# Tidying of the attention score matmul loop and of the vector-engine wait in the S4 convolution loop

A Trainium2 kernel in raw Bass, reviewed for correctness before it was run.

## The reference

~~~python
import numpy as np
import jax
import jax.numpy as jnp
def _softmax(x, axis=-1):
    return jax.nn.softmax(x, axis=axis)
def _gelu(x):
    return jax.nn.gelu(x, approximate=True)
def _silu(x):
    return jax.nn.silu(x)
def _sigmoid(x):
    return jax.nn.sigmoid(x)
def _layernorm(x, axis=-1, eps=1e-05):
    m = jnp.mean(x, axis=axis, keepdims=True)
    v = jnp.var(x, axis=axis, keepdims=True)
    return (x - m) / jnp.sqrt(v + eps)
def _scatter_add(tgt, idx, src, axis=0):
    return tgt.at[idx].add(src)
def _segment_sum(src, seg, n):
    return jax.ops.segment_sum(src, seg, n)
kernel_name = 'mk_hybrid_d1_jaxref_r4_97bbbd'
def setup_inputs(seed: int=0):
    np.random.seed(seed)
    _w = jnp.asarray
    def _L0_attn_a_setup():
        import jax, jax.numpy as jnp
        import numpy as np
        B, L, D = (2, 512, 256)
        H = 16
        HD = D // H
        WINDOW = 64
        def _window_mask(seq_len, window_size, dtype):
            half = window_size // 2
            i = jnp.arange(seq_len)[:, None]
            j = jnp.arange(seq_len)[None, :]
            allowed = jnp.abs(i - j) <= half
            return jnp.where(allowed, jnp.zeros((), dtype), jnp.asarray(-jnp.inf, dtype))
        key = jax.random.key(seed)
        k1, k2, k3 = jax.random.split(key, 3)
        s = 0.02
        return {'x': jax.random.normal(k1, (B, L, D), dtype=jnp.float32), 'w_qkv': jax.random.normal(k2, (D, 3 * D), dtype=jnp.float32) * s, 'b_qkv': jnp.zeros((3 * D,), dtype=jnp.float32), 'w_out': jax.random.normal(k3, (D, D), dtype=jnp.float32) * s, 'b_out': jnp.zeros((D,), dtype=jnp.float32)}
    _L0_attn_a_in = _L0_attn_a_setup()
    def _L0_attn_b_setup():
        import jax, jax.numpy as jnp
        import numpy as np
        B, L, H, N = (16, 256, 256, 64)
        def _s4_block(x, log_dt, A_real_log, A_imag, C_real, C_imag, D, W_out, b_out):
            Lq = x.shape[1]
            dt = jnp.exp(log_dt)
            A = -jnp.exp(A_real_log) + 1j * A_imag
            C = C_real + 1j * C_imag
            dtA = dt[:, None] * A
            coef = C * (jnp.exp(dtA) - 1.0) / A
            vand = jnp.exp(dtA[:, :, None] * jnp.arange(Lq, dtype=jnp.float32))
            kern = 2.0 * jnp.einsum('hn,hnl->hl', coef, vand).real
            n = 2 * Lq
            k_f = jnp.fft.rfft(kern, n=n)
            u_f = jnp.fft.rfft(x, n=n, axis=1)
            y = jnp.fft.irfft(u_f * k_f.T[None], n=n, axis=1)[:, :Lq, :]
            y = jax.nn.gelu(y + x * D)
            z = y @ W_out + b_out
            a, g = jnp.split(z, 2, axis=-1)
            return a * jax.nn.sigmoid(g)
        key = jax.random.key(seed)
        k = jax.random.split(key, 8)
        x = jax.random.normal(k[0], (B, L, H), dtype=jnp.float32)
        log_dt = np.log(0.001) + jax.random.uniform(k[1], (H,), dtype=jnp.float32) * (np.log(0.1) - np.log(0.001))
        A_real_log = jnp.log(0.5 * jnp.ones((H, N), dtype=jnp.float32))
        A_imag = jnp.pi * jnp.broadcast_to(jnp.arange(N, dtype=jnp.float32), (H, N))
        C_real = jax.random.normal(k[2], (H, N), dtype=jnp.float32) * 0.5 ** 0.5
        C_imag = jax.random.normal(k[3], (H, N), dtype=jnp.float32) * 0.5 ** 0.5
        D = jax.random.normal(k[4], (H,), dtype=jnp.float32)
        W_out = jax.random.normal(k[5], (H, 2 * H), dtype=jnp.float32) / np.sqrt(H)
        b_out = jnp.zeros((2 * H,), dtype=jnp.float32)
        return dict(x=x, log_dt=log_dt, A_real_log=A_real_log, A_imag=A_imag, C_real=C_real, C_imag=C_imag, D=D, W_out=W_out, b_out=b_out)
    _L0_attn_b_in = _L0_attn_b_setup()
    def _L0_ffn_setup():
        import jax, jax.numpy as jnp
        import numpy as np
        BLOCK = 16
        _GRID = jnp.array([0.0, 0.5, 1.0, 1.5, 2.0, 3.0, 4.0, 6.0], dtype=jnp.float32)
        _MID = jnp.array([0.25, 0.75, 1.25, 1.75, 2.5, 3.5, 5.0], dtype=jnp.float32)
        def fp4_quant_dequant(x):
            shape = x.shape
            xb = x.reshape(shape[:-1] + (shape[-1] // BLOCK, BLOCK))
            scale = jnp.max(jnp.abs(xb), axis=-1, keepdims=True) / 6.0
            scale = jnp.maximum(scale, jnp.float32(1e-12))
            xn = xb / scale
            idx = jnp.searchsorted(_MID, jnp.abs(xn))
            q = _GRID[idx] * jnp.sign(xn) * scale
            return q.reshape(shape)
        def fp4_linear(x, w):
            xq = fp4_quant_dequant(x)
            wq = fp4_quant_dequant(w)
            return jnp.einsum('bsk,nk->bsn', xq, wq)
        key = jax.random.key(seed)
        k1, k2, k3, k4 = jax.random.split(key, 4)
        H, I = (256, 704)
        x = jax.random.normal(k1, (4, 1024, H), dtype=jnp.float32)
        w_gate = jax.random.normal(k2, (I, H), dtype=jnp.float32) * 0.02
        w_up = jax.random.normal(k3, (I, H), dtype=jnp.float32) * 0.02
        w_down = jax.random.normal(k4, (H, I), dtype=jnp.float32) * 0.02
        return {'x': x, 'w_gate': w_gate, 'w_up': w_up, 'w_down': w_down}
    _L0_ffn_in = _L0_ffn_setup()
    _d = {'L0_attn_a_x': _L0_attn_a_in['x'], 'L0_attn_a_w_qkv': _L0_attn_a_in['w_qkv'], 'L0_attn_a_b_qkv': _L0_attn_a_in['b_qkv'], 'L0_attn_a_w_out': _L0_attn_a_in['w_out'], 'L0_attn_a_b_out': _L0_attn_a_in['b_out'], 'L0_attn_b_log_dt': _L0_attn_b_in['log_dt'], 'L0_attn_b_A_real_log': _L0_attn_b_in['A_real_log'], 'L0_attn_b_A_imag': _L0_attn_b_in['A_imag'], 'L0_attn_b_C_real': _L0_attn_b_in['C_real'], 'L0_attn_b_C_imag': _L0_attn_b_in['C_imag'], 'L0_attn_b_D': _L0_attn_b_in['D'], 'L0_attn_b_W_out': _L0_attn_b_in['W_out'], 'L0_attn_b_b_out': _L0_attn_b_in['b_out'], 'L0_ffn_w_gate': _L0_ffn_in['w_gate'], 'L0_ffn_w_up': _L0_ffn_in['w_up'], 'L0_ffn_w_down': _L0_ffn_in['w_down']}
    _x0 = _d['L0_attn_a_x']
    _d['L0_attn_a_x'] = jax.random.normal(jax.random.fold_in(jax.random.key(seed), 1), (4, 1024, 256), dtype=_x0.dtype)
    del _x0
    return _d
def reference(L0_attn_a_x, L0_attn_a_w_qkv, L0_attn_a_b_qkv, L0_attn_a_w_out, L0_attn_a_b_out, L0_attn_b_log_dt, L0_attn_b_A_real_log, L0_attn_b_A_imag, L0_attn_b_C_real, L0_attn_b_C_imag, L0_attn_b_D, L0_attn_b_W_out, L0_attn_b_b_out, L0_ffn_w_gate, L0_ffn_w_up, L0_ffn_w_down):
    def _L0_attn_a_ref(x, w_qkv, b_qkv, w_out, b_out):
        import jax, jax.numpy as jnp
        import numpy as np
        B, L, D = (2, 512, 256)
        H = 16
        HD = D // H
        WINDOW = 64
        def _window_mask(seq_len, window_size, dtype):
            half = window_size // 2
            i = jnp.arange(seq_len)[:, None]
            j = jnp.arange(seq_len)[None, :]
            allowed = jnp.abs(i - j) <= half
            return jnp.where(allowed, jnp.zeros((), dtype), jnp.asarray(-jnp.inf, dtype))
        b, l, d = x.shape
        qkv = x @ w_qkv + b_qkv
        qkv = qkv.reshape(b, l, 3, H, HD)
        q = jnp.transpose(qkv[:, :, 0], (0, 2, 1, 3))
        k = jnp.transpose(qkv[:, :, 1], (0, 2, 1, 3))
        v = jnp.transpose(qkv[:, :, 2], (0, 2, 1, 3))
        scale = 1.0 / np.sqrt(HD)
        scores = jnp.einsum('bhqd,bhkd->bhqk', q, k) * scale
        scores = scores + _window_mask(l, WINDOW, scores.dtype)[None, None]
        attn = jax.nn.softmax(scores, axis=-1)
        out = jnp.einsum('bhqk,bhkd->bhqd', attn, v)
        out = jnp.transpose(out, (0, 2, 1, 3)).reshape(b, l, d)
        return out @ w_out + b_out
    def _L0_attn_b_ref(x, log_dt, A_real_log, A_imag, C_real, C_imag, D, W_out, b_out):
        import jax, jax.numpy as jnp
        import numpy as np
        B, L, H, N = (16, 256, 256, 64)
        def _s4_block(x, log_dt, A_real_log, A_imag, C_real, C_imag, D, W_out, b_out):
            Lq = x.shape[1]
            dt = jnp.exp(log_dt)
            A = -jnp.exp(A_real_log) + 1j * A_imag
            C = C_real + 1j * C_imag
            dtA = dt[:, None] * A
            coef = C * (jnp.exp(dtA) - 1.0) / A
            vand = jnp.exp(dtA[:, :, None] * jnp.arange(Lq, dtype=jnp.float32))
            kern = 2.0 * jnp.einsum('hn,hnl->hl', coef, vand).real
            n = 2 * Lq
            k_f = jnp.fft.rfft(kern, n=n)
            u_f = jnp.fft.rfft(x, n=n, axis=1)
            y = jnp.fft.irfft(u_f * k_f.T[None], n=n, axis=1)[:, :Lq, :]
            y = jax.nn.gelu(y + x * D)
            z = y @ W_out + b_out
            a, g = jnp.split(z, 2, axis=-1)
            return a * jax.nn.sigmoid(g)
        return _s4_block(x, log_dt, A_real_log, A_imag, C_real, C_imag, D, W_out, b_out)
    def _L0_ffn_ref(x, w_gate, w_up, w_down):
        import jax, jax.numpy as jnp
        import numpy as np
        BLOCK = 16
        _GRID = jnp.array([0.0, 0.5, 1.0, 1.5, 2.0, 3.0, 4.0, 6.0], dtype=jnp.float32)
        _MID = jnp.array([0.25, 0.75, 1.25, 1.75, 2.5, 3.5, 5.0], dtype=jnp.float32)
        def fp4_quant_dequant(x):
            shape = x.shape
            xb = x.reshape(shape[:-1] + (shape[-1] // BLOCK, BLOCK))
            scale = jnp.max(jnp.abs(xb), axis=-1, keepdims=True) / 6.0
            scale = jnp.maximum(scale, jnp.float32(1e-12))
            xn = xb / scale
            idx = jnp.searchsorted(_MID, jnp.abs(xn))
            q = _GRID[idx] * jnp.sign(xn) * scale
            return q.reshape(shape)
        def fp4_linear(x, w):
            xq = fp4_quant_dequant(x)
            wq = fp4_quant_dequant(w)
            return jnp.einsum('bsk,nk->bsn', xq, wq)
        gate = fp4_linear(x, w_gate)
        y = fp4_linear(x, w_up)
        h = jax.nn.silu(gate) * y
        return fp4_linear(h, w_down)
    x = L0_attn_a_x
    x = x + _L0_attn_a_ref(_layernorm(x, axis=-1), L0_attn_a_w_qkv, L0_attn_a_b_qkv, L0_attn_a_w_out, L0_attn_a_b_out)
    x = x + _L0_ffn_ref(_layernorm(x, axis=-1), L0_ffn_w_gate, L0_ffn_w_up, L0_ffn_w_down)
    x = x + _L0_attn_b_ref(_layernorm(x, axis=-1), L0_attn_b_log_dt, L0_attn_b_A_real_log, L0_attn_b_A_imag, L0_attn_b_C_real, L0_attn_b_C_imag, L0_attn_b_D, L0_attn_b_W_out, L0_attn_b_b_out)
    x = x + _L0_ffn_ref(_layernorm(x, axis=-1), L0_ffn_w_gate, L0_ffn_w_up, L0_ffn_w_down)
    return x
_drawn_inputs = setup_inputs
def setup_inputs(seed=0):
    import zlib
    import numpy as np
    out = dict(_drawn_inputs(seed))
    spreads = {'L0_attn_a_b_qkv': (0.0, 0.1),
     'L0_attn_a_b_out': (0.0, 0.1),
     'L0_attn_b_A_real_log': (-0.6931471824645996, 0.2),
     'L0_attn_b_b_out': (0.0, 0.1)}
    factors = {'L0_attn_a_w_qkv': 3.796}
    for name, (base, spread) in spreads.items():
        noise = np.random.default_rng([zlib.crc32(name.encode()), seed]).standard_normal(out[name].shape)
        drawn = base * np.exp(spread * noise) if base else spread * noise
        out[name] = jnp.asarray(drawn.astype(out[name].dtype))
    for name, factor in factors.items():
        out[name] = (out[name] * factor).astype(out[name].dtype)
    return out
~~~

## The kernel before

This version passed the check below.

Parts that the change does not touch are left out, as marked.

~~~python
from contextlib import ExitStack
import numpy as np
import concourse.bass as bass
from concourse import mybir
F32 = mybir.dt.float32
BF16 = mybir.dt.bfloat16
I32 = mybir.dt.int32
ALU = mybir.AluOpType
ACT = mybir.ActivationFunctionType
AX = mybir.AxisListType
P = 128
BATCH, SEQ, D = 4, 1024, 256
DT = D // P
TPB = SEQ // P
NT = BATCH * TPB
HEADS, HD = 16, 16
HALF_WINDOW = 32
QW = 32
KW = QW + 2 * HALF_WINDOW
HEAD_AT = list(range(0, HEADS, 2)) + list(range(1, HEADS, 2))
WPT = P // QW
VC = HD + 1
FF = 704
FFT = -(-FF // P)
BLOCK = 16
MODES = 64
CH = 64
CPT = P // CH
NCHUNK = SEQ // CH
LA, LB = 32, 32
TAIL = P + CH - CH
ROW = SEQ + P
TW = SEQ + CH
EPS = 1e-5
NEG = -1e30
TWO22 = float(2 ** 22)
TIE = 1.0 - 2.0 ** -22
MAGIC = 1.5 * 2 ** 23
# ... lines 39 to 64 left out
def hybrid_block_kernel(nc, a, out):
    pe, act, dve, pool, sp = nc.tensor, nc.scalar, nc.vector, nc.gpsimd, nc.sync
    ctx = ExitStack()
    with ctx:
        def sb(name, shape, dt, where=ctx):
            return where.enter_context(nc.sbuf_tensor(name, shape, dt))
        def line(name, step=1):
            return Line(ctx.enter_context(nc.semaphore(name)), step)
        def dram(name, shape, dt):
            return nc.dram_tensor(name, shape, dt, kind="Internal").ap()
        waits = Waits()
        need = waits.need
        PE, DV, AC, PO = line("pe_done"), line("dve_done"), line("act_done"), line("pool_done")
# ... lines 78 to 86 left out
        banks = ctx.enter_context(nc.psum_tensor("banks", [P, 8, 512], F32))
# ... lines 88 to 97 left out
        identb = sb("identb", [P, P], BF16)
        wmask = sb("wmask", [P, 3, KW], BF16)
        zeros = sb("zeros", [P, 512], F32)
        mhalf = sb("mhalf", [P, 1], F32)
# ... lines 102 to 118 left out
        for v in range(3):
            for g in range(WPT):
                rows = wmask[QW * g:QW * (g + 1), v, :]
                need(pool, m_id)
                m_id = PO.mark(pool.affine_select(out=rows, in_=rows, compare_op=ALU.is_ge, fill=NEG, base=0,
                                                  pattern=[[1, KW]], channel_multiplier=-1))
                need(pool, m_id)
                m_id = PO.mark(pool.affine_select(out=rows, in_=rows, compare_op=ALU.is_ge, fill=NEG,
                                                  base=2 * HALF_WINDOW, pattern=[[-1, KW]], channel_multiplier=1))
        need(pool, m_id)
        m_id = PO.mark(pool.memset(wmask[0:QW, 0, 0:HALF_WINDOW], NEG))
        m_const = PO.mark(pool.memset(wmask[P - QW:P, 2, KW - HALF_WINDOW:KW], NEG))
        xin = a["x"].rearrange("b (t p) d -> p (b t) d", p=P)
        xout = out.rearrange("b (t p) d -> p (b t) d", p=P)
# ... lines 133 to 147 left out
        def matmul3(o, lhs, rhs, start, stop):
            pe.matmul(o, lhs[0], rhs[0], start=start, stop=False)
            pe.matmul(o, lhs[0], rhs[1], start=False, stop=False)
            return pe.matmul(o, lhs[1], rhs[0], start=False, stop=stop)
        def norm(dst, src, slot, src_mark, free):
            need(dve, src_mark)
# ... lines 154 to 165 left out
        def fp4(src, nb, work, src_mark, rows=P):
# ... lines 167 to 170 left out
            need(dve, src_mark, *work["free"])
            m = DV.mark(dve.tensor_reduce(s[0:rows, 0:nb], blk(src), AX.X, ALU.max, apply_absolute_value=True))
            yield
            need(dve, m)
# ... lines 175 to 190 left out
            m = DV.mark(dve.scalar_tensor_tensor(out=flat(work["q"]), in0=flat(work["mag"]), scalar=1.5 * TWO22,
                                                 in1=flat(work["t"]), op0=ALU.max, op1=ALU.subtract, reverse1=True))
            need(pool, m, m_s)
            m = PO.mark(pool.tensor_tensor(blk(work["q"]), blk(work["q"]), wide(s), ALU.mult))
# ... lines 195 to 205 left out
        with ExitStack() as own:
# ... lines 207 to 237 left out
            def weight_rows(k):
# ... lines 239 to 247 left out
                for c in range(nk):
                    kk = min(P, cols - c * P)
                    mt = pe.transpose(banks[0:kk, 4 * i + c // 4, (c % 4) * P:(c % 4) * P + rows],
                                      work[i]["q"][0:rows, c * P:c * P + kk], ident[0:rows, 0:rows])
                mt = PE.mark(mt)
                raw_free[i] = [box[-1]]
                work[i]["free"] = [mt]
                yield
                parts = []
                for c in range(nk):
                    kk = min(P, cols - c * P)
                    src = banks[0:kk, 4 * i + c // 4, (c % 4) * P:(c % 4) * P + rows]
                    dst = [wdn[0:kk, v, c, r * P:r * P + rows] if kind == 2 else
                           wgu[0:kk, v, c, kind, r * P:r * P + rows] for v in range(2)]
                    parts.append((dst, src))
# ... lines 263 to 271 left out
        def attention(own, start):
            xn = [sb(f"at_xn{i}", [P, D], F32, own) for i in range(2)]
            xT = [sb(f"at_xT{i}", [P, 2, DT, P], BF16, own) for i in range(2)]
            qk = sb("qk_hilo", [P, 2, 2, DT, 2, SEQ // 2], BF16, own)
            Q = sb("q_stack", [P, 2, HEADS // 2, SEQ], BF16, own)
            K = sb("k_stack", [P, 2, HEADS // 2, SEQ + 2 * HALF_WINDOW], BF16, own)
            vt = [sb(f"v_tok{i}", [P, HEADS, VC], F32, own) for i in range(2)]
            vw = [sb(f"v_win{i}", [KW, WPT, HEADS * VC], F32, own) for i in range(2)]
            pr = [sb(f"probs{i}", [P, HEADS, KW], F32, own) for i in range(2)]
            pT = sb("probsT", [KW, HEADS, P], F32, own)
            mx = [sb(f"rowmax{i}", [P, HEADS], F32, own) for i in range(2)]
            rs = sb("rowsum", [P, HEADS], F32, own)
            oh = sb("heads_out", [P, HEADS, HD], F32, own)
            oT = sb("heads_outT", [P, 2, DT, P], BF16, own)
            need(pool, *start)
            for b in range(2):
                for e in (0, SEQ + HALF_WINDOW):
                    mk = PO.mark(pool.memset(K[:, b, :, e:e + HALF_WINDOW], 0.0))
            for i in range(2):
                mk = PO.mark(pool.memset(vt[i][:], 1.0))
            m_pad = [mk]
            m_edge = []
            for b in range(BATCH):
                for e in (0, SEQ + HALF_WINDOW):
                    m_edge.append(dma(sp, v_rows[b, e:e + HALF_WINDOW, :], zeros[0:HALF_WINDOW, 0:HEADS * VC],
                                      m_zero))
            st = dict(xn=[[], []], xT=[[], []], b0=[], b1=[], vt=[[], []], qk=[[], []], stack=[[], []],
                      vw=[[], []], pr=[[], []], b25=[], pT=[], b6=[], b7=[], oh=[], oT=[])
            m_v = [None] * NT
            m_stack = [None] * (2 * BATCH)
            def project(n):
                i = n % 2
                slot, pos = (n // 4) % 2, (n % 4) * P
                box = []
                yield from result(norm(xn[i][:], x[:, n, :], i, x_mark[n], st["xn"][i]), box)
                need(pe, box[-1], *wall, *st["b0"])
                for c in range(DT):
                    mt = pe.transpose(banks[:, 0, c * P:(c + 1) * P], xn[i][:, c * P:(c + 1) * P], ident[:])
                mt = PE.mark(mt)
                st["xn"][i] = [mt]
                yield
                src = banks[:, 0, 0:D].rearrange("p (c t) -> p c t", c=DT)
                ms = split((xT[i][:, 0], xT[i][:, 1]), src, D, mt, st["xT"][i])
                yield
                need(pe, *ms, *st["b1"])
                first = True
                for w in range(2 * DT):
                    o = banks[:, 1, w * P:(w + 1) * P]
                    pe.matmul(o, bias3[:, B_QKV + w * P:B_QKV + (w + 1) * P], ones3[:], start=first, stop=False,
                              skip_group_check=True)
                    first = False
                    for c in range(DT):
                        for lv, rv in ((0, 0), (0, 1), (1, 0)):
                            mm = pe.matmul(o, wqkv[:, lv, c, w * P:(w + 1) * P], xT[i][:, rv, c], start=False,
                                           stop=(c == DT - 1 and lv == 1), skip_group_check=True)
                m_qk = PE.mark(mm)
                yield
                o = banks[:, 0, D:2 * D]
                pe.matmul(o, ones3[:], bias3[:, B_QKV + 2 * D:B_QKV + 3 * D], start=True, stop=False)
                for c in range(DT):
                    mm = matmul3(o, (xT[i][:, 0, c], xT[i][:, 1, c]),
                                 (wqkv[:, 0, c, 2 * D:3 * D], wqkv[:, 1, c, 2 * D:3 * D]), False, c == DT - 1)
                m_vp = PE.mark(mm)
                st["xT"][i] = [m_vp]
                src = banks[:, 1, :].rearrange("p (w c t) -> p w c t", w=2, c=DT)
                dst = [qk[:, slot, :, :, v, pos:pos + P] for v in range(2)]
                ms = split(dst, src, 4 * P, m_qk, st["qk"][slot] if n % 4 == 0 else [])
                st["b1"] = list(ms)
                yield
                need(act, m_vp, *m_pad, *st["vt"][i])
                m = AC.mark(act.activation(vt[i][:, :, 0:HD], banks[:, 0, D:2 * D].rearrange("p (h d) -> p h d", h=HEADS),
                                           ACT.Copy))
                st["b0"] = [m, ms[0], ms[1]]
                b, t = n // TPB, n % TPB
                r0 = HALF_WINDOW + t * P
                m_v[n] = dma(sp, v_rows[b, r0:r0 + P, :], vt[i][:].rearrange("p h c -> p (h c)"), m)
                st["vt"][i] = [m_v[n]]
                yield
                if n % 4 == 3:
                    half = n // 4
                    rows = []
                    for w in range(2):
                        for c in range(DT):
                            for v in range(2):
                                dst = qk_rows[slot, w, v, 8 * c:8 * c + 8].rearrange("h d t -> (h d) t")
                                rows.append(dma(sp, dst, qk[:, slot, w, c, v, :], *ms,
                                                *(st["stack"][slot] if st["stack"][slot] else [])))
                    st["qk"][slot] = rows
                    bb, c0 = b % 2, (half % 2) * (SEQ // 2)
                    done = []
                    for w, (dst, off) in enumerate(((Q, 0), (K, HALF_WINDOW))):
                        for par in range(2):
                            for r, v in enumerate(((0, 1, 0), (0, 0, 1))[w]):
                                src = qk_rows[slot, w, v].rearrange("(s e) d t -> e d s t", e=2)[par]
                                p0 = 64 * par + 16 * r
                                done.append(dma(sp, dst[p0:p0 + 16, bb, :, off + c0:off + c0 + SEQ // 2], src,
                                                *rows, *att_done.get(n - 8, []), *m_pad))
                    st["stack"][slot] = done
                    m_stack[half] = done
            att_done = {}
            def attend(n):
                i = n % 2
                b, t = n // TPB, n % TPB
                bb = b % 2
                halves = [2 * b + t // 4] + ([2 * b + 1] if t == 3 else [])
                near = [m_v[n]] + ([m_v[n + 1]] if t < TPB - 1 else []) + ([m_v[n - 1]] if t else [])
                src = v_rows[b]
                src = bass.AP(tensor=src.tensor, offset=src.offset + t * P * HEADS * VC,
                              ap=[[HEADS * VC, KW], [QW * HEADS * VC, WPT], [1, HEADS * VC]])
                m_vw = dma(sp, vw[i][:], src, *near, *m_edge, *st["vw"][i])
                need(pe, *[m for h in halves for m in m_stack[h]], *st["b25"], m_const)
                for g4 in range(4):
                    bank = banks[:, 2 + g4, 0:4 * KW]
                    var = [0 if t == 0 else 1, 1, 1, 2 if t == TPB - 1 else 1]
                    kind = 0 if t == 0 else 2 if t == TPB - 1 else 1
                    pe.matmul(bank.rearrange("p (h k) -> p h k", h=4), identb[:],
                              wmask[:, kind, :].unsqueeze(1).to_broadcast([P, 4, KW]), start=True, stop=False,
                              skip_group_check=True)
                for g4, hh in ((g, h) for g in (0, 1) for h in range(8)):
                    g4, hh = (g4, hh // 2) if hh % 2 == 0 else (g4 + 2, hh // 2)
                    if True:
                        h = HEAD_AT[4 * g4 + hh]
                        p0 = 64 * (h % 2)
                        for g in range(WPT):
                            q0 = t * P + g * QW
                            mm = pe.matmul(banks[g * QW:(g + 1) * QW, 2 + g4, hh * KW:(hh + 1) * KW],
                                           Q[p0:p0 + 48, bb, h // 2, q0:q0 + QW],
                                           K[p0:p0 + 48, bb, h // 2, q0:q0 + KW], start=False, stop=True,
                                           skip_group_check=True)
                m_s = PE.mark(mm)
                yield
                sc = banks[:, 2:6, 0:4 * KW].rearrange("p g (h k) -> p g h k", h=4)
                need(dve, m_s)
                m = DV.mark(dve.tensor_reduce(mx[i][:].rearrange("p (g h) -> p g h", g=4), sc, AX.X, ALU.max))
                yield
                need(dve, m, *st["pr"][i])
                ms = []
                for g4 in range(4):
                    m = DV.mark(dve.tensor_tensor(pr[i][:, 4 * g4:4 * g4 + 4, :], sc[:, g4],
                                                  mx[i][:, 4 * g4:4 * g4 + 4].unsqueeze(2).to_broadcast([P, 4, KW]),
                                                  ALU.subtract))
                    need(act, m)
                    ms.append(AC.mark(act.activation(pr[i][:, 4 * g4:4 * g4 + 4, :], pr[i][:, 4 * g4:4 * g4 + 4, :],
                                                     ACT.Exp, scale=float(HD) ** -0.5)))
                    yield
                m_sub = m
                need(pe, m_sub)
                m_t = []
                for g4 in range(4):
                    need(pe, ms[g4])
                    for hh in range(4):
                        mm = pe.transpose(banks[0:KW, 2 + g4, hh * P:(hh + 1) * P], pr[i][:, 4 * g4 + hh, :], ident[:])
                    m_t.append(PE.mark(mm))
                st["pr"][i] = [m_t[-1]]
                yield
                ev = []
                for g4 in range(4):
                    need(act, m_t[g4], *st["pT"])
                    ev.append(AC.mark(act.activation(pT[:, 4 * g4:4 * g4 + 4, :],
                                                     banks[0:KW, 2 + g4, :].rearrange("p (h t) -> p h t", h=4), ACT.Copy)))
                    yield
                st["b25"] = [ev[-1]]
                need(pe, m_vw, *st["b6"])
                first = True
                for j, h in enumerate(HEAD_AT):
                    need(pe, ev[j // 4])
                    for g in range(WPT):
                        mm = pe.matmul(banks[g * QW:(g + 1) * QW, 6, h * VC:(h + 1) * VC],
                                       pT[:, j, g * QW:(g + 1) * QW], vw[i][:, g, h * VC:(h + 1) * VC],
                                       start=(j == 0), stop=True, skip_group_check=True)
                m_o = PE.mark(mm)
                st["pT"], st["vw"][i] = [m_o], [m_o]
                yield
                o = banks[:, 6, 0:HEADS * VC].rearrange("p (h c) -> p h c", h=HEADS)
                need(dve, m_o)
                m = DV.mark(dve.reciprocal(rs[:].unsqueeze(2), o[:, :, HD:VC]))
                yield
                need(dve, m, *st["oh"])
                m = DV.mark(dve.tensor_tensor(oh[:], o[:, :, 0:HD], rs[:].unsqueeze(2).to_broadcast([P, HEADS, HD]),
                                              ALU.mult))
                st["b6"] = [m]
                yield
                need(pe, m, *st["b7"])
                ohf = oh[:].rearrange("p h d -> p (h d)")
                for c in range(DT):
                    mm = pe.transpose(banks[:, 7, c * P:(c + 1) * P], ohf[:, c * P:(c + 1) * P], ident[:])
                m = PE.mark(mm)
                st["oh"] = [m]
                yield
                ms = split((oT[:, 0], oT[:, 1]), banks[:, 7, 0:D].rearrange("p (c t) -> p c t", c=DT), D, m, st["oT"])
                yield
                need(pe, *ms)
                pe.matmul(banks[:, 7, D:2 * D], ones3[:], bias3[:, B_OUT:B_OUT + D], start=True, stop=False)
                for c in range(DT):
                    mm = matmul3(banks[:, 7, D:2 * D], (oT[:, 0, c], oT[:, 1, c]), (wout[:, 0, c], wout[:, 1, c]),
                                 False, c == DT - 1)
                m = PE.mark(mm)
                st["oT"] = [m]
                yield
                need(dve, m, x_mark[n])
                x_mark[n] = DV.mark(dve.tensor_tensor(x[:, n, :], banks[:, 7, D:2 * D], x[:, n, :], ALU.add))
                st["b7"] = [x_mark[n]]
                att_done[n] = [m_s, x_mark[n]]
            for n in range(TPB):
                yield from project(n)
            for n in range(NT):
                ahead = project(n + TPB) if n + TPB < NT else None
                yield from both(attend(n), ahead)
        def both(*tracks):
            tracks = [t for t in tracks if t is not None]
            while tracks:
                for t in list(tracks):
                    try:
                        next(t)
                    except StopIteration:
                        tracks.remove(t)
                yield
        def feed_forward(own, tag, start, store):
            xn = [sb(f"{tag}_xn{i}", [P, D], F32, own) for i in range(2)]
            xw = [fp4_work(own, f"{tag}_x{i}", D) for i in range(2)]
            hw = [fp4_work(own, f"{tag}_h{i}", FF) for i in range(2)]
            xT = [sb(f"{tag}_xT{i}", [P, 2, DT, P], BF16, own) for i in range(2)]
            gate = [sb(f"{tag}_gate{i}", [P, FF], F32, own) for i in range(2)]
            h = [sb(f"{tag}_hid{i}", [P, FF], F32, own) for i in range(2)]
            hT = [sb(f"{tag}_hT{i}", [P, 2, FFT, P], BF16, own) for i in range(2)]
            need(pe, *start)
            need(act, *start)
            need(dve, *start)
            need(pool, *start)
            half = FF // 2
            st = dict(xn=[[], []], xT=[[], []], b03=[], b4=[], b5=[], b67=[], gate=[[], []], h=[[], []], hT=[[], []])
            m_xT = [None] * NT
            m_hq = [None] * NT
            tail = FF - (FFT - 1) * P
            def quantise_x(n):
                i = n % 2
                box = []
                yield from result(norm(xn[i][:], x[:, n, :], i, x_mark[n], st["xn"][i]), box)
                yield from result(fp4(xn[i], D // BLOCK, xw[i], box[-1]), box)
                st["xn"][i] = [box[-1]]
                need(pe, box[-1], *st["b4"], m_const)
                for c in range(DT):
                    mm = pe.transpose(banks[:, 4, c * P:(c + 1) * P], xw[i]["q"][:, c * P:(c + 1) * P], ident[:])
                m = PE.mark(mm)
                xw[i]["free"] = [m]
                yield
# ... lines 518 to 521 left out
            def hidden(n):
                i = n % 2
                need(pe, *m_xT[n], *st["b03"])
                for w in range(2):
                    for hf in range(2):
                        for c in range(DT):
                            mm = matmul3(banks[:, 2 * w + hf, 0:half], (xT[i][:, 0, c], xT[i][:, 1, c]),
                                         [wgu[:, v, c, w, hf * half:(hf + 1) * half] for v in range(2)],
                                         c == 0, c == DT - 1)
                    m = PE.mark(mm)
                    if w == 0:
                        m_g = m
# ... lines 534 to 549 left out
            def down(n):
                i = n % 2
                need(pe, m_hq[n], *st["b67"])
                for c in range(FFT):
                    kk = P if c < FFT - 1 else tail
                    mm = pe.transpose(banks[0:kk, 6 + c // 4, (c % 4) * P:(c % 4 + 1) * P],
                                      hw[i]["q"][:, c * P:c * P + kk], ident[:])
                m = PE.mark(mm)
                hw[i]["free"] = [m]
                yield
# ... lines 560 to 567 left out
                for c in range(FFT):
                    kk = P if c < FFT - 1 else tail
                    mm = matmul3(banks[:, 5, 0:D], [hT[i][0:kk, v, c] for v in range(2)],
                                 [wdn[0:kk, v, c] for v in range(2)], c == 0, c == FFT - 1)
                m = PE.mark(mm)
                st["hT"][i] = [m]
                yield
# ... lines 575 to 579 left out
            for s in range(NT + 2):
                yield from both(hidden(s - 1) if 1 <= s <= NT else None,
                                down(s - 2) if s >= 2 else None,
                                quantise_x(s) if s < NT else None)
        def kernels(own, start):
            HC = 32
            N = HC * LB
# ... lines 587 to 602 left out
            TWO_PI = 6.283184
# ... lines 604 to 614 left out
            for k in range(4):
                for t in range(DT):
                    mm = pe.transpose(banks[:, k // 2, (k % 2) * D + t * P:(k % 2) * D + (t + 1) * P],
                                      par[:, k, t].rearrange("p a n -> p (a n)"), ident[:])
            m = PE.mark(mm)
            need(dve, m)
            m = DV.mark(dve.tensor_copy(pn[:].rearrange("p k d -> p (k d)"), banks[:, 0:2, :].rearrange("p a b -> p (a b)")))
# ... lines 622 to 675 left out
            def sine(dst, turns, kk, phase, phase_rad, free):
# ... lines 677 to 680 left out
                need(act, chain[0])
                bias = 0.0 if phase_rad is None else phase_rad
                return AC.mark(act.activation(dst, kk, ACT.Sin, bias=bias, scale=-TWO_PI))
            m = sine(s["er"][:], s["f"][:], s["t1"][:], ph[:, 0:1], ph[:, 1:2], [])
# ... lines 685 to 726 left out
            for c in range(D // HC):
# ... lines 728 to 739 left out
                tt(v3(big["a"]), by_h(s["f32"]), by_b, ALU.mult)
                m = sine(big["cos"][:], big["a"][:], big["k"][:], ph[:, 0:1], ph[:, 1:2], [])
                yield
                m2 = sine(big["sin"][:], big["a"][:], big["k"][:], 0.0, None, [m])
                tt(v3(big["mag"]), by_h(s["dre32"]), by_b, ALU.mult)
                need(act, chain[0])
                m3 = AC.mark(act.activation(big["mag"][:], big["mag"][:], ACT.Exp))
                yield
                need(dve, m, m2, m3)
                tt(v3(big["cos"]), v3(big["cos"]), by_h(s["al"]), ALU.mult)
                tt(v3(big["sin"]), v3(big["sin"]), by_h(s["be"]), ALU.mult)
                yield
                tt(big["P"][:], big["cos"][:], big["sin"][:], ALU.add)
                tt(big["P"][:], big["P"][:], big["mag"][:], ALU.mult)
                yield
                for j in range(HC // 16):
                    i = j % 2
                    h0 = c * HC + j * 16
                    need(pe, chain[0], m_c1, m_c, *free_bank[i])
                    bank = banks[0:LA, i, :]
                    pe.matmul(bank, e31[:], drow[:, h0:h0 + 16, :].rearrange("p h b -> p (h b)"), start=True,
                              stop=False, skip_group_check=True)
                    for hh in range(16):
                        q = (j * 16 + hh) * LB
                        mm = pe.matmul(bank[:, hh * LB:(hh + 1) * LB], big["P"][:, q:q + LA], big["Q"][:, q:q + LB],
                                       start=False, stop=True, skip_group_check=True)
                    m = PE.mark(mm)
                    free_pq = [m]
                    ks = split((kh[i][:, 0, :], kh[i][:, 1, :]), bank, 512, m, free_kh[i])
                    free_bank[i] = list(ks)
                    free_kh[i] = []
                    for v in range(2):
                        dst = kern_rev[h0:h0 + 16, v, 0:SEQ].rearrange("h (a b) -> a h b", b=LB)
                        free_kh[i].append(dma(sp, dst, kh[i][:, v, :].rearrange("p (h b) -> p h b", b=LB), *ks))
                    rows += free_kh[i]
                    yield
            zb = zeros[:].bitcast(BF16)
            dst = kern_rev[:, :, SEQ:ROW].rearrange("(p c) v z -> p (c v) z", p=P)
            rows.append(dma(sp, dst, zb[:, 0:4 * P].rearrange("p (c z) -> p c z", c=4), m_zero))
            m_kern.extend(rows)
        m_kern = []
        stores = []
        def s4(own, start):
            X = sb("s4_x", [P, BATCH * NCHUNK, 2, D], BF16, own)
            y = sb("s4_y", [P, NT, D], F32, own)
            G = 4
            RING = 4
            T = [sb(f"s4_t{i}", [P, G, TW], BF16, own) for i in range(RING)]
            xn = [sb(f"s4_xn{i}", [P, D], F32, own) for i in range(2)]
            xh = [sb(f"s4_xh{i}", [P, 2, D], BF16, own) for i in range(2)]
            yT = [sb(f"s4_yT{i}", [P, 2, DT, P], BF16, own) for i in range(2)]
            sg = [sb(f"s4_sg{i}", [P, D], F32, own) for i in range(2)]
            for e in (pe, act, dve, pool):
                need(e, *start)
            t_free = [[] for _ in range(RING)]
            m_T = {}
            def load_toeplitz(g):
                r = g % RING
                ms = []
                for v in range(2):
                    src = bass.AP(tensor=kern_rev.tensor, offset=kern_rev.offset + (g * G * 2 + v) * ROW,
                                  ap=[[1, CH], [2 * ROW, G], [1, TW]])
                    ms.append(dma(sp, T[r][v * CH:(v + 1) * CH], src, *m_kern, *t_free[r], *start))
                m_T[g] = ms
            for g in range(RING - 1):
                load_toeplitz(g)
            xh_free = [[], []]
            m_X = []
            def spread(n):
                i = n % 2
                box = []
                yield from result(norm(xn[i][:], x[:, n, :], i, x_mark[n], []), box)
                need(act, box[-1], *xh_free[i])
                m = AC.mark(act.activation(xh[i][:, 0, :], xn[i][:], ACT.Copy))
                need(dve, m, *xh_free[i])
                m = DV.mark(dve.tensor_tensor(xh[i][:, 1, :], xn[i][:], xh[i][:, 0, :], ALU.subtract))
                yield
                xh_free[i] = []
                for j in range(CPT):
                    for dup in range(2):
                        xh_free[i].append(dma(act if dup else sp, X[dup * CH:(dup + 1) * CH, CPT * n + j, :, :],
                                              xh[i][j * CH:(j + 1) * CH, :, :], m, *start))
                m_X.extend(xh_free[i])
            for n in range(0, NT, 2):
                yield from both(spread(n), spread(n + 1))
            Xv = X[:].rearrange("p (b j) v d -> p v b j d", b=BATCH)
            CPB = 8
            NB = 4
            bank_free = [[] for _ in range(NB)]
            windows = [0, -1] + list(range(1, NCHUNK - 1))
            for h in range(D):
                g = h // G
                if h % G == 0:
                    need(pe, *m_T[g], *(m_X if h == 0 else []))
                bk = (h // CPB) % NB
                if h % CPB == 0:
                    need(pe, *bank_free[bk])
                bank = banks[:, bk, (h % CPB) * 64:(h % CPB + 1) * 64].rearrange("p (v b i) -> p v b i", v=2, b=BATCH)
                for m_ in windows:
                    i0 = max(0, -(-m_ // 2))
                    j0 = CPT * i0 - m_
                    u = SEQ - P - CH * m_
                    mm = pe.matmul(bank[:, :, :, i0:TPB], T[g % RING][:, h % G, u:u + P],
                                   Xv[:, :, :, j0:j0 + CPT * (TPB - i0) - 1:CPT, h], start=(m_ == 0), stop=True,
                                   skip_group_check=True)
                if h % G == G - 1:
                    t_free[g % RING] = [PE.mark(mm)]
                    if g + RING - 1 < D // G:
                        load_toeplitz(g + RING - 1)
                if h % CPB == CPB - 1:
                    m = PE.mark(pe.nop()) if False else t_free[g % RING][0]
                    need(dve, m)
                    src = banks[:, bk, :].rearrange("p (c v n) -> p c n v", c=CPB, v=2)
                    dst = y[:, :, h - CPB + 1:h + 1].rearrange("p n c -> p c n")
                    m = DV.mark(dve.tensor_reduce(dst, src, AX.X, ALU.add))
                    bank_free[bk] = [m]
                    need(act, m)
                    m_gelu = AC.mark(act.activation(dst, dst, ACT.Gelu_apprx_tanh))
                    yield
            yT_free = [[], []]
            b_t = [[], []]
            b_z = [[], []]
            sg_free = [[], []]
            def gate(n):
                i = n % 2
                need(pe, m_gelu, *b_t[i])
                for c in range(DT):
                    mm = pe.transpose(banks[:, 4 + i, c * P:(c + 1) * P], y[:, n, c * P:(c + 1) * P], flip[:])
                m = PE.mark(mm)
                yield
                ms = split((yT[i][:, 0], yT[i][:, 1]), banks[:, 4 + i, 0:D].rearrange("p (c t) -> p c t", c=DT), D, m,
                           yT_free[i])
                b_t[i] = list(ms)
                yield
                need(pe, *ms, *b_z[i])
                o = banks[:, 6 + i, :]
                pe.matmul(o, ones3[:], bias3[:, B_S4:B_S4 + 2 * D], start=True, stop=False)
                for c in range(DT):
                    mm = matmul3(o, (yT[i][:, 0, c], yT[i][:, 1, c]), (ws4[:, 0, c], ws4[:, 1, c]), False, c == DT - 1)
                m = PE.mark(mm)
                yT_free[i] = [m]
                yield
                need(act, m, *sg_free[i])
                ma = AC.mark(act.activation(sg[i][:], o[:, D:2 * D], ACT.Sigmoid))
                yield
                need(dve, ma)
                m = DV.mark(dve.tensor_tensor(sg[i][:], o[:, 0:D], sg[i][:], ALU.mult))
                b_z[i] = [m]
                yield
                need(dve, m, x_mark[n])
                x_mark[n] = DV.mark(dve.tensor_tensor(x[:, n, :], x[:, n, :], sg[i][:], ALU.add))
                sg_free[i] = [x_mark[n]]
            for n in range(0, NT, 2):
                yield from both(gate(n), gate(n + 1))
        def run(stage, *args):
            with ExitStack() as own:
                for _ in stage(own, *args):
                    pass
            return [(ln, ln.count) for ln in (PE, DV, AC, PO, *free_lines)]
        start = [(ln, ln.count) for ln in (PE, DV, AC, PO, *free_lines)]
        start = run(kernels, start)
        start = run(attention, start)
        for e in (sp,):
            need(e, *start)
        start = run(lambda own, s: feed_forward(own, "f1", s, False), start)
        start = run(s4, start)
        need(sp, *start)
        start = run(lambda own, s: feed_forward(own, "f2", s, True), start)
        need(sp, *start)
_INS = {"x": "L0_attn_a_x", "w_qkv": "L0_attn_a_w_qkv", "b_qkv": "L0_attn_a_b_qkv", "w_out": "L0_attn_a_w_out",
        "b_out": "L0_attn_a_b_out", "log_dt": "L0_attn_b_log_dt", "A_real_log": "L0_attn_b_A_real_log",
        "A_imag": "L0_attn_b_A_imag", "C_real": "L0_attn_b_C_real", "C_imag": "L0_attn_b_C_imag",
        "D": "L0_attn_b_D", "w_s4": "L0_attn_b_W_out", "b_s4": "L0_attn_b_b_out", "w_gate": "L0_ffn_w_gate",
        "w_up": "L0_ffn_w_up", "w_down": "L0_ffn_w_down"}
def kernel(**inputs):
    import concourse.bacc as bacc
    from concourse.bass_utils import run_bass_kernel_spmd
    nc = bacc.Bacc("TRN2", target_bir_lowering=False, num_devices=1)
    arrays, aps = {}, {}
    for short, name in _INS.items():
        v = np.ascontiguousarray(inputs[name])
        arrays[f"in_{short}"] = v
        aps[short] = nc.dram_tensor(f"in_{short}", v.shape, mybir.dt.from_np(v.dtype), kind="ExternalInput").ap()
    out = nc.dram_tensor("out_x", (BATCH, SEQ, D), F32, kind="ExternalOutput").ap()
    hybrid_block_kernel(nc, aps, out)
    r = run_bass_kernel_spmd(nc, [arrays], core_ids=[0])
    return r.results[0]["out_x"]
~~~

## The change

The edit simplifies two places without meaning to change the instruction stream. In `attend` it drops a list that nothing reads and takes the score matmuls out of an always-true `if`. In `s4` it replaces a conditional expression, whose `nop` branch can never be taken, with a direct wait on the marks held in `t_free` for the current ring slot. The vector engine then reduces a PSUM bank once the matmuls of its eight channels are done.

~~~diff
--- before.py
+++ after.py
@@ -381,24 +381,22 @@
                 m_vw = dma(sp, vw[i][:], src, *near, *m_edge, *st["vw"][i])
                 need(pe, *[m for h in halves for m in m_stack[h]], *st["b25"], m_const)
                 for g4 in range(4):
                     bank = banks[:, 2 + g4, 0:4 * KW]
-                    var = [0 if t == 0 else 1, 1, 1, 2 if t == TPB - 1 else 1]
                     kind = 0 if t == 0 else 2 if t == TPB - 1 else 1
                     pe.matmul(bank.rearrange("p (h k) -> p h k", h=4), identb[:],
                               wmask[:, kind, :].unsqueeze(1).to_broadcast([P, 4, KW]), start=True, stop=False,
                               skip_group_check=True)
                 for g4, hh in ((g, h) for g in (0, 1) for h in range(8)):
                     g4, hh = (g4, hh // 2) if hh % 2 == 0 else (g4 + 2, hh // 2)
-                    if True:
-                        h = HEAD_AT[4 * g4 + hh]
-                        p0 = 64 * (h % 2)
-                        for g in range(WPT):
-                            q0 = t * P + g * QW
-                            mm = pe.matmul(banks[g * QW:(g + 1) * QW, 2 + g4, hh * KW:(hh + 1) * KW],
-                                           Q[p0:p0 + 48, bb, h // 2, q0:q0 + QW],
-                                           K[p0:p0 + 48, bb, h // 2, q0:q0 + KW], start=False, stop=True,
-                                           skip_group_check=True)
+                    h = HEAD_AT[4 * g4 + hh]
+                    p0 = 64 * (h % 2)
+                    for g in range(WPT):
+                        q0 = t * P + g * QW
+                        mm = pe.matmul(banks[g * QW:(g + 1) * QW, 2 + g4, hh * KW:(hh + 1) * KW],
+                                       Q[p0:p0 + 48, bb, h // 2, q0:q0 + QW],
+                                       K[p0:p0 + 48, bb, h // 2, q0:q0 + KW], start=False, stop=True,
+                                       skip_group_check=True)
                 m_s = PE.mark(mm)
                 yield
                 sc = banks[:, 2:6, 0:4 * KW].rearrange("p g (h k) -> p g h k", h=4)
                 need(dve, m_s)
@@ -846,10 +844,9 @@
                     t_free[g % RING] = [PE.mark(mm)]
                     if g + RING - 1 < D // G:
                         load_toeplitz(g + RING - 1)
                 if h % CPB == CPB - 1:
-                    m = PE.mark(pe.nop()) if False else t_free[g % RING][0]
-                    need(dve, m)
+                    need(dve, *t_free[g % RING])
                     src = banks[:, bk, :].rearrange("p (c v n) -> p c n v", c=CPB, v=2)
                     dst = y[:, :, h - CPB + 1:h + 1].rearrange("p n c -> p c n")
                     m = DV.mark(dve.tensor_reduce(dst, src, AX.X, ALU.add))
                     bank_free[bk] = [m]
~~~

## The check

The check is the build for the chip, then a run in the instruction-level simulator with its race detector on. The run must end, and the outputs must be finite and agree with the reference within bounds. The ways it can end:

A. it passes
B. a data race: two accesses to the same memory (SBUF, PSUM or DRAM) that nothing orders, a PSUM bank conflict among them
C. a semaphore race: a wait that different increments can meet, or an increment or clear that is not ordered with a wait and can change what the wait sees
D. deadlock or hang: instructions wait on each other for ever, whether the build finds the cycle, the simulator stops, or the run times out
E. NaN or inf turns up in an output or on the way
F. wrong values: finite, but they differ from the reference by more than the check allows
G. a read of memory that was never written or still holds another tile's data, or an access out of bounds
H. the build refuses the kernel: no space, an operand or instruction that the hardware rules do not allow, or a check of the builder such as low-precision accumulation
I. the chip stops the program with an error

## The review, before the run

The risk lies in three places: the re-indented loop body, the replaced wait, and any name that later code took from a deleted line.

**The wait in `s4` (least trust).** The old line gave `m` the value `t_free[g % RING][0]`, and `need(dve, m)` waited on it. The new line is `need(dve, *t_free[g % RING])`. The two agree only if the list holds exactly one mark at that point.
- The block runs when `h % CPB == CPB - 1`, so h = 7, 15, ..., 255, which is 32 times. For each such h, `h % G == G - 1` also holds, because 8 is a multiple of 4.
- So `t_free[g % RING] = [PE.mark(mm)]` ran earlier in the same trip. It gives one element, marked on the last of that channel's 16 matmuls. g is 1, 3, ..., 63 and the slot is 1 or 3.
- `load_toeplitz(g + RING - 1)` runs between the two lines. It uses slot (g+3) % 4, reads `t_free` there, and assigns only `m_T[g]`. Its own `r`, `ms` and `g` are local, so the caller's `g` is untouched.
- `need` takes marks as varargs throughout, as in `need(e, *start)`. Element 0 of the list and the unpacked list are therefore the same single mark.
- The old `PE.mark(pe.nop())` sat in the branch of `if False`, so it emitted no instruction and no increment. Removing it leaves the PE count as it was.
- `m` is assigned again by `DV.mark(dve.tensor_reduce(...))` before `bank_free[bk] = [m]` and `need(act, m)`. No reader needs the deleted value.

**PSUM banks in `s4`.** Eight channels of 64 columns fill 512 fp32, one bank. The PE mark follows all eight channels in PE program order, so the reduction starts after the whole bank is written. The bank comes round after four groups behind `need(pe, *bank_free[bk])`. Nothing here moved.

**Score loop in `attend`.** The body from `h = HEAD_AT[4 * g4 + hh]` to the end of the matmul moves left by one level and stays inside `for g4, hh in ...`.
- The re-mapping line still comes first. Outer value 0 gives groups 0 and 2 with `hh` 0 to 3, and outer value 1 gives groups 1 and 3. All 16 heads are visited once, with four query windows each, so 64 matmuls.
- `m_s = PE.mark(mm)` stays outside the loop and marks the last of them. The DVE reduction waits on it with `need(dve, m_s)`.
- Consecutive heads still alternate partitions 0 and 64 and banks 2+g4 and 4+g4, so the order and placement of row tiles are unchanged.
- The mask matmul still opens each bank with `start=True` over 128 partitions and 4 × 96 = 384 columns. As the Trainium skill's PSUM page explains, that clears the written bits of the bank on the quadrants written, then sets them on those columns. The score matmuls with `start=False` therefore add to the mask as before.

**Deleted `var`.** The mask operand uses `wmask[:, kind, :]`, and `kind` remains. No shown line of `attend` reads `var`, and as a local of that function it cannot be read elsewhere.

**Remaining items.**
- Scoping: the generator's own `g` and `h` do not leak. The inner `for g in range(WPT)` and `h` are assigned as before, and later loops assign their own.
- Semaphores: the sequence of marks and waits on PE, DV, AC, PO and the DMA lines is identical.
- Shapes, dtypes, allocation and DMA patterns: untouched.
- Uninitialised reads and numerics: the same instructions with the same operands.

Every suspicion reduces to an identical instruction stream, and the earlier version passed.

A 97%, B 0.6%, C 0.4%, D 0.4%, E 0.2%, F 0.6%, G 0.3%, H 0.4%, I 0.1%.

Forecast: A.

## The result

The version passed the check.

## Which parts matter

Each of these was run through the same check:

- the change without its part at lines 385 to 385 (from `var = [0 if t == 0 else 1, 1, 1, 2 if t == TPB - 1 else 1]`) of the kernel before: passed the check
- the change without its part at lines 392 to 400 (from `if True:`) of the kernel before: passed the check
- the change without its part at lines 850 to 851 (from `m = PE.mark(pe.nop()) if False else t_free[g % RING][0]`) of the kernel before: passed the check

## Why

The change passes because, as far as the printed lines show, it alters the Python text and leaves the emitted work alone. Three places could have made that untrue.

**The vector-engine wait in `s4`.** The reduction reads `banks[:, bk, :]`, which the TensorEngine fills over eight channels. What orders the two is now `need(dve, *t_free[g % RING])`.
- The block is entered when `h % CPB == CPB - 1`, with `CPB = 8` and `G = 4`. At h = 7, 15, ..., 255 the earlier test `h % G == G - 1` is true as well.
- So `t_free[g % RING] = [PE.mark(mm)]` has run in the same trip. It is a one-element list, fresh, and taken on the last matmul of the eighth channel.
- The old line took element 0 of that list. The new line unpacks the list. Both give the same mark.
- The `PE.mark(pe.nop())` arm stood under `if False`. Python never evaluates it, so no instruction and no PE count is lost.
- `load_toeplitz` can run in between, but it reads `t_free` without rebinding any entry, and what it assigns outside itself is `m_T[g]`.
- The name `m` is bound again by the `tensor_reduce` line before `bank_free[bk] = [m]`.

A small slip would have mattered. At h = 7, g is 1. A wait on slot 0 would have found the mark of g = 0, set at h = 3. The reduction could then start while channels 4 to 7 were still being written, an unordered access to one PSUM bank. Making the `nop` arm live would have changed the work too, by adding an instruction and a PE increment; the Trainium skill's PSUM page says an increment on a trailing nop does not by itself signal that earlier matmuls have completed. Neither slip was run.

**The score loop in `attend`.** The body moved left by one level and stays under the `for`, after the re-mapping line.
- Outer values 0 and 1 with `h` from 0 to 7 give `g4` = 0 and 2, then 1 and 3, each with `hh` 0 to 3. That is 16 heads and four windows each, 64 matmuls.
- `m_s = PE.mark(mm)` stays outside the loop, and `need(dve, m_s)` precedes the row maximum.

Moving the body left one level further would have issued only the last head's matmuls, leaving the other heads with mask values alone and so wrong results. Losing the re-mapping line would have let `hh` reach 7, where columns 672 to 768 lie outside the 512 of a bank. Neither was run.

**The deleted list `var`.** All of `attend` is printed, and nothing in it reads `var`. The mask operand uses `kind`, which stays. Deleting `kind` in its place would have left `attend` with no binding of its own for a name that the mask operand reads (not run).

**The runs.** The full change passed. The change without the `var` deletion passed, without the re-indentation passed, and without the new wait line passed. So no part is needed to make up for another, which fits three independent rewrites with no effect on the work.

**What is not settled.** No instruction listings of the two versions were compared, so identity of the streams is read from the code. The definitions of `need` and `mark` are among the lines left out. That `need` takes several marks follows from calls such as `need(e, *start)`.

## On a chip

No run on a chip is shown. The Trainium skill's PSUM page says that writes from different row tiles of one tiling mode into one bank and quadrant at once raise a collision; by the code, banks 2 and 3 take score matmuls only from row start 0 and banks 4 and 5 only from row start 64, as before the change. How the full-height mask matmul and the 48-row score matmuls that follow it in the same bank behave on silicon is settled by nothing shown.

## The review in hindsight

The forecast was right. The deciding step was the count in the `s4` wait: at every h where the reduction runs, the list was rebound in the same trip and, as the review says, "It gives one element, marked on the last of that channel's 16 matmuls." That makes element 0 and the unpacked list the same wait. The review also followed `m` to its next binding and noticed that the `nop` arm emitted nothing, which closes the question of the PE count.

There is one small slip. The review says that `load_toeplitz(g + RING - 1)` "runs between the two lines". The guard `g + RING - 1 < D // G` allows that only up to g = 60, so at g = 61 and g = 63 it does not run. Nothing depends on this, because the function does not write `t_free`.

## What to carry to other kernels

When a tidying edit replaces a wait on one element of a list with a wait on the whole list, count the list's elements and find the line that last bound it before the wait, on every trip that reaches it. When a conditional with a constant test is removed, confirm that the dead arm emitted no instruction and no semaphore increment, and that the name it assigned is bound again before its next reader. When a loop body is re-indented, check that the mark after the loop still falls on the last instruction and that the set of indices is the same.
